# Cross-attention plus FP8 feed-forward, software-pipelined over eight batch pairs: ordering of the quantisation-step buffers and placement of the first layer norm's group statistics

A Trainium2 kernel in raw Bass, reviewed for correctness before it was run.

## The reference

~~~python
import numpy as np
import jax
import jax.numpy as jnp
def _softmax(x, axis=-1):
    return jax.nn.softmax(x, axis=axis)
def _gelu(x):
    return jax.nn.gelu(x, approximate=True)
def _silu(x):
    return jax.nn.silu(x)
def _sigmoid(x):
    return jax.nn.sigmoid(x)
def _layernorm(x, axis=-1, eps=1e-05):
    m = jnp.mean(x, axis=axis, keepdims=True)
    v = jnp.var(x, axis=axis, keepdims=True)
    return (x - m) / jnp.sqrt(v + eps)
def _scatter_add(tgt, idx, src, axis=0):
    return tgt.at[idx].add(src)
def _segment_sum(src, seg, n):
    return jax.ops.segment_sum(src, seg, n)
kernel_name = 'mk_xattn_ffn_d1_seqx_r4_abb50d'
def setup_inputs(seed: int=0):
    np.random.seed(seed)
    _w = jnp.asarray
    def _rec_inputs():
        import jax
        import jax.numpy as jnp
        _rk = jax.random.key(seed)
        x = -0.0003929 + 0.9999 * jax.random.normal(jax.random.fold_in(_rk, 1), (16, 112, 256), jnp.float32)
        _lenS = 112 - jax.random.randint(jax.random.fold_in(_rk, 7), (16,), 0, max(1, 112 // 4) + 1, jnp.int32)
        _lenS2 = 375 - jax.random.randint(jax.random.fold_in(_rk, 8), (16,), 0, max(1, 375 // 4) + 1, jnp.int32)
        _ctx_512P = jax.random.normal(jax.random.fold_in(_rk, 11), (16, 16, 128), jnp.float32)
        _ctx_512c = jax.random.dirichlet(jax.random.fold_in(_rk, 511), 0.3 * jnp.ones((16,), jnp.float32), (16, 375))
        _ctx_512t = jnp.einsum('bsk,bkd->bsd', _ctx_512c, _ctx_512P)
        _ctx_512t = _ctx_512t * jax.lax.rsqrt(jnp.mean(jnp.square(_ctx_512t)) + 1e-12) * 0.953939
        ctx_512 = 4.13588e-05 + 0.999923 * (_ctx_512t + 0.3 * jax.random.normal(jax.random.fold_in(_rk, 611), (16, 375, 128), jnp.float32))
        return (x, ctx_512)
    x, ctx_512 = _rec_inputs()
    def _L0_xattn_setup():
        import jax, jax.numpy as jnp
        import numpy as np
        B, LQ, LK = (8, 512, 512)
        QD, KD, VD = (256, 128, 128)
        key = jax.random.key(seed)
        ks = jax.random.split(key, 9)
        s = 0.02
        return {'query': jax.random.normal(ks[0], (B, LQ, QD), jnp.float32), 'key': jax.random.normal(ks[1], (B, LK, KD), jnp.float32), 'value': jax.random.normal(ks[2], (B, LK, VD), jnp.float32), 'Wq': jax.random.normal(ks[3], (QD, QD), jnp.float32) * s, 'bq': jnp.zeros((QD,), jnp.float32), 'Wk': jax.random.normal(ks[4], (KD, QD), jnp.float32) * s, 'bk': jnp.zeros((QD,), jnp.float32), 'Wv': jax.random.normal(ks[5], (VD, QD), jnp.float32) * s, 'bv': jnp.zeros((QD,), jnp.float32)}
    _L0_xattn_all = _L0_xattn_setup()
    _L0_xattn_in = {k: v for k, v in _L0_xattn_all.items() if k in ('Wq', 'bq', 'Wk', 'bk', 'Wv', 'bv')}
    del _L0_xattn_all
    def _L0_ffn_setup():
        import jax, jax.numpy as jnp
        import numpy as np
        FP8_MAX = 448.0
        FP8 = jnp.float8_e4m3fn
        key = jax.random.key(seed)
        kx, kw, kb = jax.random.split(key, 3)
        B, S, D_in, D_out = (4, 2048, 256, 256)
        x = jax.random.normal(kx, (B, S, D_in), dtype=jnp.float32)
        w = jax.random.normal(kw, (D_out, D_in), dtype=jnp.float32) * 0.02
        weight_scale = jnp.maximum(jnp.max(jnp.abs(w)), 1e-12) / FP8_MAX
        weight = (w / weight_scale).astype(FP8)
        bias = jax.random.normal(kb, (D_out,), dtype=jnp.float32) * 0.01
        return {'x': x, 'weight': weight, 'weight_scale': weight_scale, 'bias': bias}
    _L0_ffn_all = _L0_ffn_setup()
    _L0_ffn_in = {k: v for k, v in _L0_ffn_all.items() if k in ('weight', 'weight_scale', 'bias')}
    del _L0_ffn_all
    return {'x': x, 'ctx_512': ctx_512, 'L0_xattn_Wq': _L0_xattn_in['Wq'], 'L0_xattn_bq': _L0_xattn_in['bq'], 'L0_xattn_Wk': _L0_xattn_in['Wk'], 'L0_xattn_bk': _L0_xattn_in['bk'], 'L0_xattn_Wv': _L0_xattn_in['Wv'], 'L0_xattn_bv': _L0_xattn_in['bv'], 'L0_ffn_weight': _L0_ffn_in['weight'], 'L0_ffn_weight_scale': _L0_ffn_in['weight_scale'], 'L0_ffn_bias': _L0_ffn_in['bias']}
def reference(x, ctx_512, L0_xattn_Wq, L0_xattn_bq, L0_xattn_Wk, L0_xattn_bk, L0_xattn_Wv, L0_xattn_bv, L0_ffn_weight, L0_ffn_weight_scale, L0_ffn_bias):
    import jax
    import jax.numpy as jnp
    def _L0_xattn_ref(query, key, value, Wq, bq, Wk, bk, Wv, bv):
        import jax, jax.numpy as jnp
        import numpy as np
        B, LQ, LK = (8, 512, 512)
        QD, KD, VD = (256, 128, 128)
        q = jnp.einsum('bld,de->ble', query, Wq) + bq
        k = jnp.einsum('bld,de->ble', key, Wk) + bk
        v = jnp.einsum('bld,de->ble', value, Wv) + bv
        scores = jnp.einsum('bqe,bke->bqk', q, k)
        attn = jax.nn.softmax(scores, axis=-1)
        out = jnp.einsum('bqk,bke->bqe', attn, v)
        return out
    def _L0_ffn_ref(x, weight, weight_scale, bias):
        import jax, jax.numpy as jnp
        import numpy as np
        FP8_MAX = 448.0
        FP8 = jnp.float8_e4m3fn
        amax = jnp.max(jnp.abs(x), axis=-1, keepdims=True)
        x_scale = jnp.maximum(amax, 1e-12) / FP8_MAX
        qinput = (x / x_scale).astype(FP8)
        A = qinput.astype(x.dtype) * x_scale
        Bm = weight.astype(x.dtype) * weight_scale
        out = jnp.einsum('bsk,nk->bsn', A, Bm) + bias
        return out.astype(x.dtype)
    x = x + _L0_xattn_ref(_layernorm(x, axis=-1), ctx_512, ctx_512, L0_xattn_Wq, L0_xattn_bq, L0_xattn_Wk, L0_xattn_bk, L0_xattn_Wv, L0_xattn_bv)
    x = x + _L0_ffn_ref(_layernorm(x, axis=-1), L0_ffn_weight, L0_ffn_weight_scale, L0_ffn_bias)
    return x
_drawn_inputs = setup_inputs
def setup_inputs(seed=0):
    import zlib
    import numpy as np
    out = dict(_drawn_inputs(seed))
    spreads = {'L0_xattn_bq': (0.0, 0.377), 'L0_xattn_bk': (0.0, 0.8), 'L0_xattn_bv': (0.0, 0.1)}
    factors = {'L0_ffn_bias': 5.937}
    for name, (base, spread) in spreads.items():
        noise = np.random.default_rng([zlib.crc32(name.encode()), seed]).standard_normal(out[name].shape)
        drawn = base * np.exp(spread * noise) if base else spread * noise
        out[name] = jnp.asarray(drawn.astype(out[name].dtype))
    for name, factor in factors.items():
        out[name] = (out[name] * factor).astype(out[name].dtype)
    return out
~~~

## The kernel before

This version failed with a data race:

~~~text
RaceCondition: Single-core race (core 0)
WRITE(q_step_0) without proper synchronization with prior op READ(q_step_0) which is DVE instruction #71, but this WRITE is only synchronized with DVE instructions through #70.
Prior Instruction I-798 : DVE TensorScalarPtr wait:S[rstd_2_ready]>=3 out=[dt.float32@out_scale_0_set:[[2, 112], [1, 2]]] in=[dt.float32@q_step_0_set:[[2, 112], [1, 2]], dt.float32@ws_neg_set:[[1, 112], [1, 1]], dt.float32@rstd_2_0_set:[[2, 112], [1, 2]]] op0=AluOpType.mult reverse0=False op1=AluOpType.mult reverse1=False apply_transpose=False is_tensor_scalar_addr=False is_scalar_tensor_tensor=True is_tensor_tensor_scan=False negate_second_output=False  update:S[out_scale_ready]++1
Current Instruction I-803 : DVE TensorScalarPtr wait:S[abs_max_ready]>=5 out=[dt.float32@q_step_0_set:[[2, 112], [1, 2]]] in=[dt.float32@abs_max_0_set:[[2, 112], [1, 2]], 0.0000000000008095430810031051, 0.002232142857142857] op0=AluOpType.max reverse0=False op1=AluOpType.mult reverse1=False apply_transpose=False is_tensor_scalar_addr=False is_scalar_tensor_tensor=False is_tensor_tensor_scan=False negate_second_output=False  update:S[q_step_ready]++1
~~~

~~~python
import concourse.bass as bass
from concourse import mybir
from contextlib import ExitStack
B, Q, DX = 16, 112, 256
K, DC = 375, 128
KP, KJ = 125, 3
PAIRS = B // 2
XC = DX // 128
FP8_MAX = 448.0
EPS = 1e-5
AMAX_FLOOR = 1e-12
CENTRE = -float(DX)
PAST = 2
GROUPS = (range(0, 1), range(1, 2), range(2, 4), range(4, 6), range(6, PAIRS))
def pairs_in(g):
    return slice(GROUPS[g].start, GROUPS[g].stop)
def groups_with(p):
    return sum(1 for pairs in GROUPS if pairs.start <= p.n)
class Pair:
    def __init__(self, half, k):
        self.half, self.k = half, k
    def back(self, pairs):
        return Pair(self.half, self.k - pairs)
    @property
    def n(self):
        return 2 * self.half + self.k
    @property
    def side(self):
        return self.k % 2
    @property
    def turn(self):
        return self.half + self.k // 2
    def exists(self):
        return not isinstance(self.half, int) or 0 <= self.n < PAIRS
def count(p, per=1, h=None, before=0):
    return 2 * per * p.half + (per * (p.k + PAST) + (per if h is None else h + 1) - before)
def xattn_ffn_kernel(nc, x, ctx, ctx_t, wq_t, wk_t, wv, bq, bv, w_t, w_scale, bias, out):
    fp32, bf16 = mybir.dt.float32, mybir.dt.bfloat16
    u8, u16, u32 = mybir.dt.uint8, mybir.dt.uint16, mybir.dt.uint32
    ALU, ACT, AX = mybir.AluOpType, mybir.ActivationFunctionType, mybir.AxisListType
    stack = ExitStack()
    with stack:
        def sb(name, shape, dt=fp32):
            return stack.enter_context(nc.sbuf_tensor(name, shape, dt))
        def ps(name, shape, dt=fp32):
            return stack.enter_context(nc.psum_tensor(name, shape, dt))
        def sem(name):
            return stack.enter_context(nc.semaphore(name))
        ident = sb("ident", [128, 128])
        ident_b = sb("ident_b", [128, 128], bf16)
        warm = sb("warm", [128, 512], bf16)
        wq_ts = sb("wq_ts", [128, XC, DX])
        wk_ts = sb("wk_ts", [128, XC, DC])
        bq_s = sb("bq_s", [128, XC])
        wqk = sb("wqk", [128, XC, DC])
        bqk = sb("bqk", [128, 1])
        wv_s = sb("wv_s", [128, DX])
        bv_b = sb("bv_b", [Q, DX])
        bias_b = sb("bias_b", [Q, DX])
        ws_s = sb("ws_s", [Q, 1])
        ws_neg = sb("ws_neg", [Q, 1])
        eps_s = sb("eps_s", [Q, 1])
        w8 = sb("w8", [128, XC, DX], u8)
        w_bits = sb("w_bits", [128, XC, DX], u16)
        w_mag = sb("w_mag", [128, XC, DX], u16)
        w_sign = sb("w_sign", [128, XC, DX], u16)
        w_sub = sb("w_sub", [128, XC, DX], bf16)
        w_abs = sb("w_abs", [128, XC, DX], bf16)
        w_b = sb("w_b", [128, XC, DX], bf16)
        x_s = sb("x_s", [Q, PAIRS, 2, DX])
        ctx_s = sb("ctx_s", [KP, PAIRS, 2, KJ, DC])
        ctx_ts = sb("ctx_ts", [DC, PAIRS, 2, K])
        stats_1 = sb("stats_1", [Q, PAIRS, 2, 6])
        moments_1 = sb("moments_1", [Q, PAIRS, 2, 2])
        log_var_1 = sb("log_var_1", [Q, PAIRS, 2])
        rstd_1 = sb("rstd_1", [Q, PAIRS, 2])
        def two(name, shape, dt=fp32):
            return [sb(f"{name}_{i}", shape, dt) for i in range(2)]
        xn = two("xn", [Q, 2, DX])
        xn_t = two("xn_t", [128, XC, 2 * Q])
        tq_t = two("tq_t", [DC, 2, Q])
        xb = two("xb", [Q, 2, DX])
        x1 = two("x1", [Q, 2, DX])
        x1b = two("x1b", [Q, 2, DX])
        sum_2 = two("sum_2", [Q, 2])
        xc = two("xc", [Q, 2, DX])
        square_sum = two("square_sum", [Q, 2])
        log_var_2 = two("log_var_2", [Q, 2])
        rstd_2 = two("rstd_2", [Q, 2])
        abs_max = two("abs_max", [Q, 2])
        q_step = two("q_step", [Q, 2])
        q_scale = two("q_scale", [Q, 2])
        out_scale = two("out_scale", [Q, 2])
        magnitude = two("magnitude", [Q, 2, DX], bf16)
        magic = two("magic", [Q, 2, DX], bf16)
        shifted = two("shifted", [Q, 2, DX])
        quant = two("quant", [Q, 2, DX], bf16)
        quant_t = two("quant_t", [128, XC, 2, Q], bf16)
        out_s = two("out_s", [Q, 2, DX])
        neg_max = sb("neg_max", [Q, 4])
        row_sum = sb("row_sum", [Q, 4])
        row_inv = sb("row_inv", [Q, 4])
        probs = two("probs", [Q, K])
        probs_t = two("probs_t", [KP, KJ, Q])
        pc_t = two("pc_t", [DC, Q])
        squares = sb("squares", [Q, DX])
        ps_x = ps("ps_x", [128, 512])
        ps_s = [ps(f"ps_s{i}", [128, 512]) for i in range(2)]
        ps_p = ps("ps_p", [128, 512])
        ps_o = [ps(f"ps_o{i}", [128, 512]) for i in range(2)]
        ps_q = ps("ps_q", [128, 1024], bf16)
        ps_f = ps("ps_f", [128, 512])
        wqk_in, wv_in, w8_in = sem("wqk_in"), sem("wv_in"), sem("w8_in")
        bv_in, bias_in, ws_in = sem("bv_in"), sem("bias_in"), sem("ws_in")
        x_in = [sem(f"x_in{i}") for i in range(len(GROUPS))]
        stats_ready, moments_ready = sem("stats_ready"), sem("moments_ready")
        log_var_1_ready, rstd_1_ready = sem("log_var_1_ready"), sem("rstd_1_ready")
        ctx_in = [sem(f"ctx_in{i}") for i in range(PAIRS)]
        ctx_t_in = [sem(f"ctx_t_in{i}") for i in range(PAIRS)]
        stored = [sem(f"stored{i}") for i in range(2)]
        ident_set, ident_ready, wqk_made, wqk_ready = sem("ident_set"), sem("ident_ready"), sem("wqk_made"), sem("wqk_ready")
        eps_ready, ws_ready, w_step = sem("eps_ready"), sem("ws_ready"), sem("w_step")
        warm_set, second_quant_ready = sem("warm_set"), sem("second_quant_ready")
        counted = {"dve": [], "act": [], "pool": [], "pe": []}
        def counting(engine, name, per=1):
            counted[engine].append((sem(name), per))
            return counted[engine][-1][0]
        def start_counts(engine, name):
            for s, per in counted[name]:
                engine.sem_inc(s, PAST * per)
        pc_ready = counting("dve", "pc_ready", 2)
        max_ready = counting("dve", "max_ready", 2)
        inv_ready = counting("dve", "inv_ready")
        x1_ready = counting("dve", "x1_ready", 2)
        abs_max_ready = counting("dve", "abs_max_ready")
        q_step_ready = counting("dve", "q_step_ready")
        q_scale_ready = counting("dve", "q_scale_ready")
        out_scale_ready = counting("dve", "out_scale_ready")
        magic_ready = counting("dve", "magic_ready")
        quant_t_ready = counting("dve", "quant_t_ready")
        shifted_ready = counting("dve", "shifted_ready", 2)
        out_ready = counting("dve", "out_ready", 2)
        xt_ready = counting("act", "xt_ready")
        tq_ready = counting("act", "tq_ready")
        probs_ready = counting("act", "probs_ready", 2)
        probs_t_ready = counting("act", "probs_t_ready", 2)
        xc_ready = counting("act", "xc_ready", 2)
        square_sum_ready = counting("act", "square_sum_ready", 2)
        log_var_2_ready = counting("act", "log_var_2_ready")
        rstd_2_ready = counting("act", "rstd_2_ready")
        magnitude_ready = counting("act", "magnitude_ready", 2)
        xn_ready = counting("pool", "xn_ready")
        xb_ready = counting("pool", "xb_ready")
        x1b_ready = counting("pool", "x1b_ready")
        quant_ready = counting("pool", "quant_ready")
        xt_made = counting("pe", "xt_made")
        tq_made = counting("pe", "tq_made")
        scores_made = counting("pe", "scores_made", 2)
        probs_t_made = counting("pe", "probs_t_made", 2)
        pc_made = counting("pe", "pc_made", 2)
        attn_made = counting("pe", "attn_made", 2)
        quant_t_made = counting("pe", "quant_t_made")
        linear_made = counting("pe", "linear_made")
        ctx_rows = ctx.rearrange("(n h) (p j) d -> n p h j d", h=2, j=KJ)
        ctx_cols = ctx_t.rearrange("(n h) d k -> n d h k", h=2)
        x_all = x.rearrange("(n h) q d -> q n h d", h=2)
        out_rows = out.rearrange("(n h) q d -> n q h d", h=2)
        KP0 = 112
        LAST_LAG = 5
        def pipeline(engine, steps):
            for u in range(PAIRS + LAST_LAG):
                steps(Pair(0, u))
        def in_step(u, n):
            return isinstance(u.half, int) and u.n == n
        def is_last(p):
            return isinstance(p.half, int) and p.n == PAIRS - 1
        def run(stage, p, *h):
            if p.exists():
                stage(p, *h)
        block = stack.enter_context(nc.Block())
        @block.sync
        def _(sp):
            def load_x(g):
                sp.dma_start(x_s[:, pairs_in(g)], x_all[:, pairs_in(g)]).then_inc(x_in[g], 16)
            def load_ctx_t(n):
                sp.dma_start(ctx_ts[:, n], ctx_cols[n]).then_inc(ctx_t_in[n], 16)
            def load_ctx(n):
                sp.dma_start(ctx_s[0:KP0, n], ctx_rows[n, 0:KP0]).then_inc(ctx_in[n], 16)
                sp.dma_start(ctx_s[KP0:KP, n], ctx_rows[n, KP0:KP]).then_inc(ctx_in[n], 16)
            def store(p):
                sp.wait_ge(out_ready, count(p, 2))
                sp.dma_start(out_rows[p.n], out_s[p.side][:]).then_inc(stored[p.side], 16)
            load_x(0)
            sp.dma_start(wk_ts[:], wk_t.rearrange("(c p) n -> p c n", p=128)).then_inc(wqk_in, 16)
            sp.dma_start(wq_ts[:], wq_t.rearrange("(c p) n -> p c n", p=128)).then_inc(wqk_in, 16)
            sp.dma_start(bq_s[:], bq).then_inc(wqk_in, 16)
            sp.dma_start(w8[:], w_t.rearrange("(c p) n -> p c n", p=128)).then_inc(w8_in, 16)
            load_ctx_t(0)
            load_x(1)
            sp.dma_start(bv_b[:], bv.rearrange("(a n) -> a n", a=1).broadcast_to([Q, DX])).then_inc(bv_in, 16)
            load_ctx(0)
            sp.dma_start(wv_s[:], wv).then_inc(wv_in, 16)
            load_ctx_t(1)
            load_x(2)
            load_ctx(1)
            sp.dma_start(bias_b[:], bias.rearrange("(a n) -> a n", a=1).broadcast_to([Q, DX])).then_inc(bias_in, 16)
            sp.dma_start(ws_s[:], w_scale.broadcast_to([Q, 1])).then_inc(ws_in, 16)
            load_ctx_t(2)
            load_ctx(2)
            load_x(3)
            load_ctx_t(3)
            load_ctx(3)
            load_x(4)
            for n in range(4, PAIRS):
                load_ctx_t(n)
                load_ctx(n)
            for n in range(PAIRS):
                store(Pair(0, n))
            for i in range(2):
                sp.wait_ge(stored[i], 16 * (1 + PAIRS // 2))
        @block.gpsimd
        def _(pool):
            def normalise_1(p):
                pool.wait_ge(moments_ready, groups_with(p))
                pool.wait_ge(rstd_1_ready, groups_with(p))
                pool.wait_ge(xt_made, count(p.back(2)))
                for h in range(2):
                    last = pool.tensor_scalar(xn[p.side][:, h], x_s[:, p.n, h], moments_1[:, p.n, h, 0:1],
                                              rstd_1[:, p.n, h:h + 1], ALU.subtract, ALU.mult)
                last.then_inc(xn_ready, 1)
            def add_bv(p):
                pool.wait_ge(bv_in, 16)
                pool.wait_ge(x_in[groups_with(p) - 1], 16)
                pool.wait_ge(x1_ready, count(p.back(2), 2))
                pool.tensor_tensor(xb[p.side][:], x_s[:, p.n], bv_b[:].unsqueeze(1).broadcast_to([Q, 2, DX]),
                                   ALU.add).then_inc(xb_ready, 1)
            def add_bias(p):
                pool.wait_ge(bias_in, 16)
                pool.wait_ge(x1_ready, count(p, 2))
                pool.wait_ge(out_ready, count(p.back(2), 2))
                pool.tensor_tensor(x1b[p.side][:], x1[p.side][:], bias_b[:].unsqueeze(1).broadcast_to([Q, 2, DX]),
                                   ALU.add).then_inc(x1b_ready, 1)
            def unshift(p):
                batches = 1 if is_last(p) else 2
                pool.wait_ge(shifted_ready, count(p, 2, batches - 1))
                pool.wait_ge(quant_t_made, count(p.back(2)))
                pool.tensor_tensor(quant[p.side][:, 0:batches], shifted[p.side][:, 0:batches],
                                   magic[p.side][:, 0:batches], ALU.subtract).then_inc(quant_ready, 1)
            def steps(u):
                run(add_bv, u.back(2))
                run(unshift, u.back(5))
                run(normalise_1, u)
                run(add_bias, u.back(5))
            start_counts(pool, "pool")
            for m in (ident, ident_b):
                pool.memset(m[:], 0.0).then_inc(ident_set, 1)
            for n, m in enumerate((ident, ident_b)):
                pool.wait_ge(ident_set, n + 1)
                pool.affine_select(out=m[:], in_=m[:], compare_op=ALU.not_equal, fill=1.0, base=0,
                                   pattern=[[-1, 128]], channel_multiplier=1).then_inc(ident_ready, 1)
            pipeline(pool, steps)
        @block.scalar
        def _(act):
            def take_rstd_1(g):
                act.wait_ge(moments_ready, g + 1)
                act.activation(log_var_1[:, pairs_in(g)], moments_1[:, pairs_in(g), :, 1], ACT.Ln,
                               bias=eps_s[:, 0:1]).then_inc(log_var_1_ready, 1)
                act.wait_ge(log_var_1_ready, g + 1)
                act.activation(rstd_1[:, pairs_in(g)], log_var_1[:, pairs_in(g)], ACT.Exp,
                               scale=-0.5).then_inc(rstd_1_ready, 1)
            def evict_wqk():
                act.wait_ge(wqk_made, 1)
                act.activation(wqk[:], ps_s[0][:, 0:XC * DC], ACT.Copy).then_inc(wqk_ready, 1)
            def evict_bqk():
                act.wait_ge(wqk_made, 2)
                act.activation(bqk[:], ps_s[1][:, 0:1], ACT.Copy).then_inc(wqk_ready, 1)
            def evict_xt(p):
                act.wait_ge(xt_made, count(p))
                act.wait_ge(tq_made, count(p.back(2)))
                act.activation(xn_t[p.side][:], ps_x[:, 0:XC * 2 * Q], ACT.Copy).then_inc(xt_ready, 1)
            def evict_tq(p):
                act.wait_ge(tq_made, count(p))
                act.wait_ge(wqk_ready, 2)
                act.wait_ge(scores_made, count(p.back(2), 2))
                act.activation(tq_t[p.side][:], ps_x[:, 0:2 * Q], ACT.Identity, bias=bqk[:, 0:1]).then_inc(tq_ready, 1)
            def exp(p, h):
                slot = 2 * p.side + h
                act.wait_ge(max_ready, count(p, 2, h))
                act.wait_ge(probs_t_made, count(p.back(1), 2, h))
                act.activation(probs[h][:], ps_s[h][0:Q, 0:K], ACT.Exp, bias=neg_max[:, slot:slot + 1],
                               accum_out=row_sum[:, slot:slot + 1]).then_inc(probs_ready, 1)
            def evict_probs_t(p, h):
                act.wait_ge(probs_t_made, count(p, 2, h))
                act.wait_ge(pc_made, count(p.back(1), 2, h))
                act.activation(probs_t[h][:], ps_p[0:KP, 0:KJ * Q], ACT.Copy).then_inc(probs_t_ready, 1)
            def centre_2(p, h):
                act.wait_ge(x1_ready, count(p, 2, h))
                act.wait_ge(shifted_ready, count(p.back(2), 2))
                act.activation(xc[p.side][:, h], x1[p.side][:, h], ACT.Identity,
                               bias=sum_2[p.side][:, h:h + 1], scale=CENTRE).then_inc(xc_ready, 1)
            def sum_squares(p, h):
                act.wait_ge(xc_ready, count(p, 2, h))
                act.wait_ge(square_sum_ready, count(p, 2, h, before=1))
                act.activation(squares[:], xc[p.side][:, h], ACT.Square,
                               accum_out=square_sum[p.side][:, h:h + 1]).then_inc(square_sum_ready, 1)
            def take_log_2(p):
                act.wait_ge(square_sum_ready, count(p, 2))
                act.activation(log_var_2[p.side][:], square_sum[p.side][:], ACT.Ln, bias=eps_s[:, 0:1],
                               scale=1.0 / (DX * CENTRE * CENTRE)).then_inc(log_var_2_ready, 1)
            def take_rstd_2(p):
                act.wait_ge(log_var_2_ready, count(p))
                act.wait_ge(out_scale_ready, count(p.back(2)))
                act.activation(rstd_2[p.side][:], log_var_2[p.side][:], ACT.Exp, scale=-0.5).then_inc(rstd_2_ready, 1)
            def take_magnitude(p, h):
                act.wait_ge(q_scale_ready, count(p))
                act.wait_ge(magic_ready, count(p.back(2)))
                act.activation(magnitude[p.side][:, h], xc[p.side][:, h], ACT.Abs,
                               scale=q_scale[p.side][:, h:h + 1]).then_inc(magnitude_ready, 1)
            def steps(u):
                if in_step(u, 0):
                    take_rstd_1(0)
                    evict_wqk()
                run(exp, u.back(1), 0)
                run(take_magnitude, u.back(3), 1)
                run(evict_xt, u)
                if in_step(u, 0):
                    evict_bqk()
                    take_rstd_1(1)
                run(take_log_2, u.back(4))
                run(evict_probs_t, u.back(1), 0)
                run(exp, u.back(1), 1)
                run(centre_2, u.back(2), 0)
                run(centre_2, u.back(2), 1)
                run(evict_tq, u)
                if in_step(u, 1):
                    take_rstd_1(2)
                if in_step(u, 3):
                    take_rstd_1(3)
                if in_step(u, 5):
                    take_rstd_1(4)
                run(take_rstd_2, u.back(4))
                run(sum_squares, u.back(3), 1)
                run(evict_probs_t, u.back(1), 1)
                run(sum_squares, u.back(2), 0)
                run(take_magnitude, u.back(2), 0)
            act.preload_act_table_set("natural_log_exp_and_others")
            start_counts(act, "act")
            act.wait_ge(eps_ready, 1)
            pipeline(act, steps)
        @block.vector
        def _(dve):
            def take_moments_1(g):
                dve.wait_ge(x_in[g], 16)
                for n in GROUPS[g]:
                    for h in range(2):
                        last = dve.bn_stats(stats_1[:, n, h], x_s[:, n, h])
                last.then_inc(stats_ready, 1)
                dve.wait_ge(stats_ready, g + 1)
                for n in GROUPS[g]:
                    for h in range(2):
                        last = dve.bn_aggr(moments_1[:, n, h], stats_1[:, n, h])
                last.then_inc(moments_ready, 1)
            def evict_pc(p, h):
                dve.wait_ge(pc_made, count(p, 2, h))
                dve.wait_ge(attn_made, count(p.back(1), 2, h))
                dve.tensor_copy(pc_t[h][:], ps_o[h][:, 0:Q]).then_inc(pc_ready, 1)
            def row_max(p, h):
                slot = 2 * p.side + h
                dve.wait_ge(scores_made, count(p, 2, h))
                dve.tensor_reduce(neg_max[:, slot:slot + 1], ps_s[h][0:Q, 0:K], AX.X, ALU.max,
                                  negate=True).then_inc(max_ready, 1)
            def invert_sums(p):
                at = slice(2 * p.side, 2 * p.side + 2)
                dve.wait_ge(probs_ready, count(p, 2))
                dve.reciprocal(row_inv[:, at], row_sum[:, at]).then_inc(inv_ready, 1)
            def residual_1(p, h):
                slot = 2 * p.side + h
                dve.wait_ge(attn_made, count(p, 2, h))
                dve.wait_ge(inv_ready, count(p))
                dve.wait_ge(xb_ready, count(p))
                dve.wait_ge(xc_ready, count(p.back(2), 2))
                dve.wait_ge(x1b_ready, count(p.back(2)))
                dve.scalar_tensor_tensor(x1[p.side][:, h], ps_o[h][0:Q, DC:DC + DX], row_inv[:, slot:slot + 1],
                                         xb[p.side][:, h], ALU.mult, ALU.add,
                                         accum_out=sum_2[p.side][:, h:h + 1]).then_inc(x1_ready, 1)
            def take_abs_max(p):
                dve.wait_ge(xc_ready, count(p, 2))
                dve.tensor_reduce(abs_max[p.side][:], xc[p.side][:], AX.X, ALU.max,
                                  apply_absolute_value=True).then_inc(abs_max_ready, 1)
            def take_q_step(p):
                dve.wait_ge(abs_max_ready, count(p))
                dve.tensor_scalar(q_step[p.side][:], abs_max[p.side][:], -CENTRE * AMAX_FLOOR * EPS ** 0.5,
                                  1.0 / FP8_MAX, ALU.max, ALU.mult).then_inc(q_step_ready, 1)
            def take_q_scale(p):
                dve.wait_ge(q_step_ready, count(p))
                dve.wait_ge(magnitude_ready, count(p.back(2), 2))
                dve.reciprocal(q_scale[p.side][:], q_step[p.side][:]).then_inc(q_scale_ready, 1)
            def take_out_scale(p):
                dve.wait_ge(rstd_2_ready, count(p))
                dve.scalar_tensor_tensor(out_scale[p.side][:], q_step[p.side][:], ws_neg[:, 0:1], rstd_2[p.side][:],
                                         ALU.mult, ALU.mult).then_inc(out_scale_ready, 1)
            def take_magic(p):
                dve.wait_ge(magnitude_ready, count(p, 2))
                dve.wait_ge(quant_ready, count(p.back(2)))
                dve.tensor_scalar(magic[p.side][:], magnitude[p.side][:], 1.5 * 2.0 ** -6, 2.0 ** 20,
                                  ALU.max, ALU.mult).then_inc(magic_ready, 1)
            def shift(p, h):
                dve.wait_ge(magic_ready, count(p))
                dve.scalar_tensor_tensor(shifted[p.side][:, h], xc[p.side][:, h], q_scale[p.side][:, h:h + 1],
                                         magic[p.side][:, h], ALU.mult, ALU.add).then_inc(shifted_ready, 1)
            def evict_quant_t(p):
                dve.wait_ge(quant_t_made, count(p))
                dve.wait_ge(linear_made, count(p.back(2)))
                dve.tensor_copy(quant_t[p.side][:], ps_q[:, 0:XC * 2 * Q]).then_inc(quant_t_ready, 1)
            def unshift_second(p):
                dve.wait_ge(shifted_ready, count(p, 2))
                dve.wait_ge(quant_t_made, count(p.back(2)))
                dve.tensor_tensor(quant[p.side][:, 1], shifted[p.side][:, 1], magic[p.side][:, 1],
                                  ALU.subtract).then_inc(second_quant_ready, 1)
            def residual_2(p, h):
                dve.wait_ge(linear_made, count(p))
                dve.wait_ge(x1b_ready, count(p))
                dve.wait_ge(out_scale_ready, count(p))
                dve.wait_ge(stored[p.side], 16 * (p.turn + 1))
                dve.scalar_tensor_tensor(out_s[p.side][:, h], ps_f[0:Q, h * DX:(h + 1) * DX],
                                         out_scale[p.side][:, h:h + 1], x1b[p.side][:, h],
                                         ALU.mult, ALU.add).then_inc(out_ready, 1)
            def decode_weights():
                def after(i):
                    dve.wait_ge(w_step, i)
                dve.wait_ge(w8_in, 16)
                dve.tensor_copy(w_bits[:], w8[:]).then_inc(w_step, 1)
                after(1)
                dve.tensor_scalar(w_mag[:], w_bits[:], 0x7F, 4, ALU.bitwise_and, ALU.logical_shift_left).then_inc(w_step, 1)
                dve.tensor_scalar(w_sign[:], w_bits[:], 0x80, 8, ALU.bitwise_and, ALU.logical_shift_left).then_inc(w_step, 1)
                after(2)
                dve.tensor_scalar(w_sub[:], w_mag[:], 7.0 * 2 ** 4, 2.0 ** -13, ALU.min, ALU.mult).then_inc(w_step, 1)
                after(4)
                dve.scalar_tensor_tensor(w_abs[:], w_mag[:].bitcast(bf16), 2.0 ** 120, w_sub[:],
                                         ALU.mult, ALU.max).then_inc(w_step, 1)
                after(5)
                dve.tensor_tensor(w_b[:].bitcast(u16), w_abs[:].bitcast(u16), w_sign[:],
                                  ALU.bitwise_or).then_inc(w_step, 1)
            def scale_weight_scale():
                dve.wait_ge(ws_in, 16)
                dve.tensor_scalar(ws_neg[:], ws_s[:], 1.0 / CENTRE, None, ALU.mult).then_inc(ws_ready, 1)
                dve.wait_ge(ws_ready, 1)
            def steps(u):
                if in_step(u, 0):
                    take_moments_1(0)
                    decode_weights()
                    take_moments_1(1)
                run(take_out_scale, u.back(4))
                run(evict_pc, u.back(1), 0)
                run(take_q_step, u.back(2))
                run(invert_sums, u.back(1))
                run(take_q_scale, u.back(2))
                run(row_max, u, 0)
                run(residual_2, u.back(4), 0)
                run(row_max, u, 1)
                run(residual_2, u.back(4), 1)
                run(evict_pc, u.back(1), 1)
                run(evict_quant_t, u.back(3))
                run(take_magic, u.back(2))
                run(residual_1, u.back(1), 0)
                run(residual_1, u.back(1), 1)
                run(shift, u.back(2), 0)
                run(shift, u.back(2), 1)
                if is_last(u.back(2)):
                    unshift_second(u.back(2))
                if in_step(u, 0):
                    take_moments_1(2)
                if in_step(u, 2):
                    scale_weight_scale()
                    take_moments_1(3)
                if in_step(u, 4):
                    take_moments_1(4)
                run(take_abs_max, u.back(1))
            dve.memset(warm[:], 0.0).then_inc(warm_set, 1)
            start_counts(dve, "dve")
            for i in range(2):
                dve.sem_inc(stored[i], 16)
            dve.memset(eps_s[:], EPS).then_inc(eps_ready, 1)
            pipeline(dve, steps)
        @block.tensor
        def _(pe):
            def keep_warm(products):
                for _ in range(products):
                    pe.matmul(ps_f[:], warm[:, 0:128], warm[:], start=True, stop=True)
            def transpose_x(p):
                pe.wait_ge(xn_ready, count(p))
                pe.wait_ge(tq_ready, count(p.back(1)))
                for c in range(XC):
                    for h in range(2):
                        at = (2 * c + h) * Q
                        last = pe.transpose(ps_x[:, at:at + Q], xn[p.side][:, h, 128 * c:128 * (c + 1)], ident[0:Q, 0:Q])
                last.then_inc(xt_made, 1)
            def project(p):
                pe.wait_ge(wqk_ready, 1)
                pe.wait_ge(xt_ready, count(p))
                for c in range(XC):
                    last = pe.matmul(ps_x[:, 0:2 * Q], wqk[:, c], xn_t[p.side][:, c], start=c == 0, stop=c == XC - 1)
                last.then_inc(tq_made, 1)
            def score(p, h):
                pe.wait_ge(tq_ready, count(p))
                pe.wait_ge(ctx_t_in[p.n], 16)
                pe.wait_ge(probs_ready, count(p.back(1), 2, h))
                pe.matmul(ps_s[h][0:Q, 0:K], tq_t[p.side][:, h], ctx_ts[:, p.n, h], start=True, stop=True)\
                    .then_inc(scores_made, 1)
            def transpose_probs(p, h):
                pe.wait_ge(probs_ready, count(p, 2, h))
                pe.wait_ge(probs_t_ready, count(p, 2, h, before=1))
                for j in range(KJ):
                    last = pe.transpose(ps_p[0:KP, j * Q:(j + 1) * Q], probs[h][:, j * KP:(j + 1) * KP], ident[0:Q, 0:Q])
                last.then_inc(probs_t_made, 1)
            def attend(p, h):
                pe.wait_ge(probs_t_ready, count(p, 2, h))
                pe.wait_ge(ctx_in[p.n], 32)
                pe.wait_ge(x1_ready, count(p.back(1), 2, h))
                for j in range(KJ):
                    last = pe.matmul(ps_o[h][:, 0:Q], ctx_s[:, p.n, h, j], probs_t[h][:, j], start=j == 0, stop=j == KJ - 1)
                last.then_inc(pc_made, 1)
            def value(p, h):
                pe.wait_ge(wv_in, 16)
                pe.wait_ge(pc_ready, count(p, 2, h))
                pe.matmul(ps_o[h][0:Q, DC:DC + DX], pc_t[h][:], wv_s[:], start=True, stop=True).then_inc(attn_made, 1)
            def transpose_quant(p):
                pe.wait_ge(quant_ready, count(p))
                if is_last(p):
                    pe.wait_ge(second_quant_ready, 1)
                pe.wait_ge(quant_t_ready, count(p.back(1)))
                for c in range(XC):
                    for h in range(2):
                        at = (2 * c + h) * Q
                        last = pe.transpose(ps_q[:, at:at + Q], quant[p.side][:, h, 128 * c:128 * (c + 1)], ident_b[0:Q, 0:Q])
                last.then_inc(quant_t_made, 1)
            def linear(p):
                pe.wait_ge(w_step, 6)
                pe.wait_ge(quant_t_ready, count(p))
                pe.wait_ge(out_ready, count(p.back(1), 2))
                for h in range(2):
                    for c in range(XC):
                        last = pe.matmul(ps_f[0:Q, h * DX:(h + 1) * DX], quant_t[p.side][:, c, h], w_b[:, c],
                                         start=c == 0, stop=c == XC - 1)
                last.then_inc(linear_made, 1)
            def steps(u):
                run(score, u.back(1), 0)
                run(score, u.back(1), 1)
                run(transpose_x, u)
                if in_step(u, 0):
                    make_bqk()
                    keep_warm(2)
                run(attend, u.back(2), 1)
                run(transpose_quant, u.back(4))
                run(transpose_probs, u.back(1), 0)
                run(value, u.back(2), 0)
                run(value, u.back(2), 1)
                run(project, u)
                if in_step(u, 0):
                    keep_warm(1)
                run(attend, u.back(1), 0)
                run(linear, u.back(4))
                run(transpose_probs, u.back(1), 1)
            def make_bqk():
                for e in range(XC):
                    last = pe.matmul(ps_s[1][:, 0:1], wk_ts[:, e], bq_s[:, e:e + 1], start=e == 0, stop=e == XC - 1)
                last.then_inc(wqk_made, 1)
            start_counts(pe, "pe")
            pe.wait_ge(warm_set, 1)
            keep_warm(7)
            pe.wait_ge(wqk_in, 48)
            for i in range(XC):
                for e in range(XC):
                    last = pe.matmul(ps_s[0][:, i * DC:(i + 1) * DC], wq_ts[:, e, 128 * i:128 * (i + 1)], wk_ts[:, e],
                                     start=e == 0, stop=e == XC - 1)
            last.then_inc(wqk_made, 1)
            pe.wait_ge(ident_ready, 2)
            pipeline(pe, steps)
def kernel(x, ctx_512, L0_xattn_Wq, L0_xattn_bq, L0_xattn_Wk, L0_xattn_bk, L0_xattn_Wv, L0_xattn_bv,
           L0_ffn_weight, L0_ffn_weight_scale, L0_ffn_bias):
    import numpy as np
    import concourse.bacc as bacc
    from concourse.bass_utils import run_bass_kernel_spmd
    ctx = np.asarray(ctx_512)
    arrays = {
        "x": np.asarray(x),
        "ctx": ctx,
        "ctx_t": ctx.reshape(B, KP, KJ, DC).transpose(0, 3, 2, 1).reshape(B, DC, K),
        "wq_t": np.asarray(L0_xattn_Wq).T,
        "wk_t": np.asarray(L0_xattn_Wk).T,
        "wv": np.asarray(L0_xattn_Wv),
        "bq": np.asarray(L0_xattn_bq).reshape(XC, 128).T,
        "bv": np.asarray(L0_xattn_bv),
        "w_t": np.asarray(L0_ffn_weight).T.view(np.uint8),
        "w_scale": np.asarray(L0_ffn_weight_scale).reshape(1, 1),
        "bias": np.asarray(L0_ffn_bias),
    }
    arrays = {f"in_{k}": np.ascontiguousarray(v) for k, v in arrays.items()}
    nc = bacc.Bacc("TRN2", target_bir_lowering=False, num_devices=1)
    args = [nc.dram_tensor(k, v.shape, mybir.dt.from_np(v.dtype), kind="ExternalInput").ap() for k, v in arrays.items()]
    args.append(nc.dram_tensor("out_0", (B, Q, DX), mybir.dt.float32, kind="ExternalOutput").ap())
    xattn_ffn_kernel(nc, *args)
    return run_bass_kernel_spmd(nc, [arrays], core_ids=[0]).results[0]["out_0"]
~~~

## The change

The kernel runs layer norm, cross-attention, a second layer norm and an FP8-quantised linear layer over eight pairs of batches, with five engines in hand-written software pipelines joined by counted semaphores. This revision makes `take_q_step` wait for the `take_out_scale` of two pairs earlier, so that each `q_step` slot is rewritten only after its last reader. It also computes the first layer norm's statistics for groups 3 and 4 one step earlier on the vector and scalar engines, so that the Pool engine has them before it normalises pairs 4 and 6.

~~~diff
--- before.py
+++ after.py
@@ -333,11 +333,11 @@
                 run(centre_2, u.back(2), 1)
                 run(evict_tq, u)
                 if in_step(u, 1):
                     take_rstd_1(2)
-                if in_step(u, 3):
+                if in_step(u, 2):
                     take_rstd_1(3)
-                if in_step(u, 5):
+                if in_step(u, 4):
                     take_rstd_1(4)
                 run(take_rstd_2, u.back(4))
                 run(sum_squares, u.back(3), 1)
                 run(evict_probs_t, u.back(1), 1)
@@ -388,8 +388,9 @@
                 dve.tensor_reduce(abs_max[p.side][:], xc[p.side][:], AX.X, ALU.max,
                                   apply_absolute_value=True).then_inc(abs_max_ready, 1)
             def take_q_step(p):
                 dve.wait_ge(abs_max_ready, count(p))
+                dve.wait_ge(out_scale_ready, count(p.back(2)))
                 dve.tensor_scalar(q_step[p.side][:], abs_max[p.side][:], -CENTRE * AMAX_FLOOR * EPS ** 0.5,
                                   1.0 / FP8_MAX, ALU.max, ALU.mult).then_inc(q_step_ready, 1)
             def take_q_scale(p):
                 dve.wait_ge(q_step_ready, count(p))
@@ -469,12 +470,13 @@
                 if is_last(u.back(2)):
                     unshift_second(u.back(2))
                 if in_step(u, 0):
                     take_moments_1(2)
+                if in_step(u, 1):
+                    take_moments_1(3)
                 if in_step(u, 2):
                     scale_weight_scale()
-                    take_moments_1(3)
-                if in_step(u, 4):
+                if in_step(u, 3):
                     take_moments_1(4)
                 run(take_abs_max, u.back(1))
             dve.memset(warm[:], 0.0).then_inc(warm_set, 1)
             start_counts(dve, "dve")
~~~

## The check

The check is the build for the chip, then a run in the instruction-level simulator with its race detector on. The run must end, and the outputs must be finite and agree with the reference within bounds. The ways it can end:

A. it passes
B. a data race: two accesses to the same memory (SBUF, PSUM or DRAM) that nothing orders, a PSUM bank conflict among them
C. a semaphore race: a wait that different increments can meet, or an increment or clear that is not ordered with a wait and can change what the wait sees
D. deadlock or hang: instructions wait on each other for ever, whether the build finds the cycle, the simulator stops, or the run times out
E. NaN or inf turns up in an output or on the way
F. wrong values: finite, but they differ from the reference by more than the check allows
G. a read of memory that was never written or still holds another tile's data, or an access out of bounds
H. the build refuses the kernel: no space, an operand or instruction that the hardware rules do not allow, or a check of the builder such as low-precision accumulation
I. the chip stops the program with an error

## The review, before the run

Notation: DVE step u handles `row_max(u)`, `residual_1(u-1)`, `shift(u-2)`, `evict_quant_t(u-3)` and `residual_2(u-4)`. The detector demands a wait or an explicit drain even between two DVE instructions that conflict on a reused slot, so same-engine reuse is checked too.

**`q_step`, the reported race.** The slot is read by `take_q_scale(p)` at step p+2 and by `take_out_scale(p)` at step p+4. It is rewritten by `take_q_step(p+2)` later in step p+4. The new `dve.wait_ge(out_scale_ready, count(p.back(2)))` names exactly that reader. For p=0 and p=1 it asks for 1 and 2, and `start_counts` gives 2. For p=2 it asks for 3, which is `take_out_scale(0)`, issued first in the same step. No self-deadlock.

**Other DVE-only reuse.**
- `abs_max`: `take_q_scale(p)` waits `q_step_ready`, so the read is finished before `take_abs_max(p+2)`.
- `q_scale`: ACT readers are covered by `magnitude_ready`. `shift(p)` is covered because `abs_max_ready(p+1)`, produced after it, was waited on at step p+3.
- `out_scale`: `residual_2(p,1)` precedes `take_magic(p+2)` in step p+4, and `shift(p+2)` waits `magic_ready`. This holds up to the last reuse, p=5 to 7.
- `row_inv` and `row_sum`: covered through `max_ready(p+2)`, which follows `invert_sums(p)` and `residual_1(p)`.
- `magic` and `shifted`: covered by `quant_ready(p)`.

**ACT-only reuse.**
- `xc`: `centre_2(p+2)` comes after `take_log_2(p)`, which waits for both `sum_squares(p)`. `shifted_ready(p)` covers the magnitude reads and the DVE reads.
- `square_sum`: `take_rstd_2(p)` waits `log_var_2_ready` before `sum_squares(p+2,0)`.
- `log_var_2`: covered by `square_sum_ready(p+2)`.
- `squares`: chained by `before=1`.

**PSUM.** `ps_x`, `ps_p`, `ps_q` and `ps_f` strictly alternate between PE and one reader. On `ps_s`, `row_max` precedes `exp`, which precedes the next `score`. On `ps_o`, `value` waits `pc_ready` and `attend` waits `x1_ready` of the previous pair. No two engines share a bank unordered.

**Moved statistics.** `moments_ready` is still incremented in order 0,1,2,3,4 (DVE steps 0,0,0,1,3), and so is `rstd_1_ready` (ACT steps 0,0,1,2,4). Each group has its own slices, so nothing is reused. The loads carry no waits on SP.

**Least trusted place: Pool's in-order queue.** `residual_1(3)` at DVE step 4 waits `x1b_ready` for pair 1. That is `add_bias(1)` at Pool step 6, behind `normalise_1(6)`, which needs `moments_ready >= 5` and `rstd_1_ready >= 5`. With group 4 at the end of DVE step 4, as before, this was a cycle.
- Now `take_moments_1(4)` ends DVE step 3 and `take_rstd_1(4)` sits in ACT step 4 after `evict_tq(4)`.
- Work ahead of it on ACT needs `x1_ready(2)` from DVE step 3 and PE step 4 through `project(4)`. Neither needs DVE step 4.
- `residual_1(2)` at DVE step 3 needs `add_bias(0)` at Pool step 5. That sits behind `normalise_1(5)`, which needs only group 3.
- `take_out_scale(0)` at DVE step 4 waits on ACT step 4 after `take_rstd_1(4)`, which needs only DVE step 3.
- Group 3: `take_rstd_1(3)` in ACT step 2 waits for the end of DVE step 1. That needs PE step 2 through `value(0,1)` and ACT step 2's `exp(1,0)`, both earlier. No cycle.

**Tail.** Thirteen steps reach `unshift(7)` and `add_bias(7)` at Pool step 12. `unshift_second(7)` writes a half disjoint from Pool's, and PE waits for both. `stored` ends at 16+4·16=80, as the final wait asks.

**Numerics and build.** Untouched by the change. Dropping `bk` is valid because it shifts each softmax row by a constant. The −256 centring cancels through `ws_neg`. Adding the magnitude times 2^20 gives FP8's 2^(e-3) step, with the subnormal floor handled. The weight decode is exact. Every semaphore has one incrementing engine, or sums DMAs to their full total, apart from the `stored` pre-increments, which come first.

Chances: A 87%, B 5%, C 1%, D 4%, E 0.5%, F 1.5%, G 0.5%, H 0.5%, I 0%.
Forecast: A

## The result

The version passed the check. It also gave the right result on a Trainium2 chip.

## Why

**The `q_step` slot.** The earlier run named the fault. `take_out_scale` (I-798, `rstd_2_ready>=3`) reads `q_step_0`. `take_q_step` (I-803, `abs_max_ready>=5`) then rewrites it, with DVE synchronised only through the instruction before the read. Counting with `PAST = 2`, 3 is pair 0 and 5 is pair 2, so both sit in DVE step 4.

The added line is `dve.wait_ge(out_scale_ready, count(p.back(2)))`. For pair 2 it asks for 2+1 = 3. `start_counts` supplies 2 and `take_out_scale(0)` supplies the third. That instruction stands first in step 4, ahead of `take_q_step(2)`, so the wait names the last reader and can always be met. Every later pair has the same distance of two.

A small slip in the distance would have broken it. `p.back(3)` would ask for 2, already met by the starting count, and leave the race. `p.back(1)` would fail sooner: for pair 1, in DVE step 3, it would ask for 3, which `take_out_scale(0)` in DVE step 4 supplies, so DVE would wait for its own later work. Neither was run.

**Group 4's statistics.** The queues are in order, so placement decides whether the waits close a loop.
- In Pool step 6, `run(normalise_1, u)` for pair 6 stands before `run(add_bias, u.back(5))` for pair 1. The first waits `moments_ready` and `rstd_1_ready` for `groups_with(p)`, which is 5.
- In DVE step 4, `residual_1(3)` waits `x1b_ready` at `count(p.back(2))`, which is `add_bias(1)`.
- In the old code `take_moments_1(4)` came after `residual_1(3)` in DVE step 4. DVE would have waited for Pool's `add_bias(1)`, held behind `normalise_1(6)`, which waits for that later DVE call.
- ACT's old place closed a second loop. `centre_2(3,0)` in ACT step 5 waits for `residual_1(3)`, and `take_rstd_1(4)` came after it in the same step.

So both halves of the move were needed. The old cycle is found by reading and was not run: the earlier run stopped at the race, earlier in step 4.

Now `take_moments_1(4)` is in DVE step 3, with `take_abs_max(2)` alone after it, and `take_rstd_1(4)` is in ACT step 4. `residual_1(2)`, ahead of the first, needs `add_bias(0)` in Pool step 5. That stands behind `normalise_1(5)`, which needs the statistics through group 3 and `transpose_x(3)` in PE step 3. `centre_2(2)`, ahead of the second, needs `residual_1(2)` and `shift(0)`, in DVE steps 3 and 2. `load_x(4)` on SP precedes every `store` and the final `stored` waits, the only SP work that waits. The passing run confirms there is no loop.

**Order of the counts.** `moments_ready` and `rstd_1_ready` are plain group counters. The calls still go 0, 1, 2, 3, 4 on each engine, so a count of 5 means group 4 is done. By reading, swapping two groups would hang the engine: in the call made too early, `dve.wait_ge(stats_ready, g + 1)` or `act.wait_ge(log_var_1_ready, g + 1)` would ask for a count that only the engine's own later call supplies. Each group owns `pairs_in(g)`, so the move adds no reuse.

**Other reused slots.** Some of the other pairs of buffers are ordered through longer chains, such as `q_scale` through `abs_max_ready` and `out_scale` through `magic_ready`. The pass with the race detector on bears these out.

**Numerics.** The arithmetic is unchanged, and the run shows the result within bounds.

**Not settled.** Nothing shows that moving group 3 was needed: by reading, its old places close no loop. Nothing shows that the unordered `q_step` rewrite would have given wrong values on a chip.

## On a chip

The result says this version gave the right result on a Trainium2 chip, which leaves open other inputs and timings that the chip did not happen to meet. The Trainium skill's VectorE page (DVE Perf Modes) says that the pipeline flush does not by itself make a read after a write on the same engine safe. It does not measure a write after a read, which is what the old `q_step` rewrite was.

## The review in hindsight

The forecast was right. Two steps decided it. One was working out that the new wait "asks for 3, which is `take_out_scale(0)`, issued first in the same step", which closes both the race and a self-deadlock. The other was following Pool's queue from `residual_1(3)` through `add_bias(1)` and `normalise_1(6)` to `take_moments_1(4)`.

One real gap lies in the account of the old version. The review says "With group 4 at the end of DVE step 4, as before, this was a cycle" and gives only the DVE half. ACT's old step 5 closed a second one, since `centre_2(3,0)` stood before `take_rstd_1(4)`. The cycle was also stated without saying that no run had reached it. The review's check of the new ACT place was sound, so the forecast did not depend on this.

It passed over whether moving group 3 was needed at all; by reading it was not.

## What to carry to other kernels

When a reused slot races, list every reader of the slot and check that a wait covers the last one on each engine and every DMA that reads it, then compute the counts for the first reuses: one pair too far back may be met by the starting count, one too near may be the engine's own later work. When work moves between steps of in-order queues, follow each wait to its producer and then to everything in front of that producer on its engine. A race report can hide a later deadlock in the same version, so a fix for the reported race alone may not be enough.
